# A change to a kernel

A Trainium2 kernel in raw Bass. Each change is traced through the code before it is run; then its result is given, and at the end why.

## The inputs

From the reference program:

~~~python
kernel_name = 'mk_gps_d2_gnn_r16_a26f34'
~~~

The reference program's inputs, by name, type and shape:

~~~text
x: float32 [3125, 256]
src: int32 [100000]
dst: int32 [100000]
edge_weight: float32 [100000]
L0_gnn_W_self: float32 [256, 256]
L0_gnn_W_neighbor: float32 [256, 256]
L0_gnn_bias: float32 [256]
L0_mix_W_qkv: float32 [256, 768]
L0_mix_b_qkv: float32 [768]
L0_mix_W_out: float32 [256, 256]
L0_mix_b_out: float32 [256]
L0_ffn_W1: float32 [256, 1024]
L0_ffn_b1: float32 [1024]
L0_ffn_Wg: float32 [1024, 8]
L0_ffn_bg: float32 [8]
L0_ffn_Wd: float32 [8, 1024, 256]
L0_ffn_bd: float32 [8, 256]
L1_gnn_weight: float32 [256, 256]
L1_gnn_bias: float32 [256]
L1_mix_Wq: float32 [256, 256]
L1_mix_bq: float32 [256]
L1_mix_Wk: float32 [256, 256]
L1_mix_bk: float32 [256]
L1_mix_Wv: float32 [256, 256]
L1_mix_bv: float32 [256]
L1_mix_Wo: float32 [256, 256]
L1_mix_bo: float32 [256]
L1_mix_W1: float32 [256, 1024]
L1_mix_b1: float32 [1024]
L1_mix_W2: float32 [1024, 256]
L1_mix_b2: float32 [256]
L1_mix_ln1_g: float32 [256]
L1_mix_ln1_b: float32 [256]
L1_mix_ln2_g: float32 [256]
L1_mix_ln2_b: float32 [256]
L1_ffn_Wg: float32 [256, 8]
L1_ffn_bg: float32 [8]
L1_ffn_W1: float32 [8, 256, 512]
L1_ffn_b1: float32 [8, 512]
L1_ffn_W2: float32 [8, 512, 256]
L1_ffn_b2: float32 [8, 256]
~~~

## The kernel

This version passes the check below. Parts that the changes do not touch are left out, as marked.

~~~python
import math
from contextlib import ExitStack
import concourse.bass as bass
from concourse import mybir
F32 = mybir.dt.float32
BF16 = mybir.dt.bfloat16
I32 = mybir.dt.int32
ALU = mybir.AluOpType
ACT = mybir.ActivationFunctionType
AX = mybir.AxisListType
N, E, D = 3125, 100000, 256
B = 125
NB = N // B
NT = E // B
KC = D // 128
GS, GR = 6, 6
CH = GS * GR
NTP = NT + CH
MAXCH = -(-NT // CH)
TR, TC = 100, NT // 100
# ... lines 21 to 27 left out
G = 5
NS = NB // G
HALVES = ((0, 3 * B), (3 * B, G * B))
PT = 2 * B
# ... lines 32 to 38 stand in the diff
    eng.wait_ge(sem, n)
    eng.sem_clear(sem)
class Chain:
    def __init__(self, eng, sem):
        self.eng, self.sem, self.n = eng, sem, 0
    def __call__(self, ins):
        ins.then_inc(self.sem, 1)
        self.n += 1
        self.eng.wait_ge(self.sem, self.n)
    def restart(self):
        if self.n:
            self.eng.sem_clear(self.sem)
        self.n = 0
def program(nc, a, out):
    ctx = ExitStack()
    with ctx:
        def sb(name, shape, dt=F32):
            return ctx.enter_context(nc.sbuf_tensor(name, shape, dt))
        def sem(name):
            return ctx.enter_context(nc.semaphore(name))
        def pair(name):
            return [sem(name + "0"), sem(name + "1")]
        banks = [ctx.enter_context(nc.psum_tensor(f"bank{i}", [128, 512], F32)) for i in range(8)]
        ps_agg, ps_kv = banks[0], banks[7]
        ps_t, ps_h, ps_y = banks[1:3], banks[3:5], banks[5:7]
# ... lines 64 to 69 left out
        rows_x = nc.dram_tensor("rows_x", (N, D), F32).ap()
        sorted_in = nc.dram_tensor("sorted_in", (E0 * CAP, D), F32).ap()
        sorted_out = nc.dram_tensor("sorted_out", (ALLP * PT, D), F32).ap()
        tile_min = nc.dram_tensor("tile_min", (TR, TC), F32).ap()
        tile_max = nc.dram_tensor("tile_max", (TR, TC), F32).ap()
        block_lo = nc.dram_tensor("block_lo", (NB, 1), I32).ap()
        block_n = nc.dram_tensor("block_n", (NB, 1), I32).ap()
# ... lines 77 to 90 left out
        src_i = sb("src_i", [B, NTP], I32)
        lo_tab = sb("lo_tab", [1, NB], I32)
        n_tab = sb("n_tab", [1, NB], I32)
        cum_tab = sb("cum_tab", [1, NB + 1], I32)
        cum_f = sb("cum_f", [1, NB + 1])
        n_f = sb("n_f", [1, NB])
        idx_cur = sb("idx_cur", [B, CH], I32)
        dst_cur = sb("dst_cur", [B, CH])
        w_cur = sb("w_cur", [B, CH])
        xg = sb("xg", [B, CH, D + 1])
        oh = sb("oh", [B, CH, B])
        inv_out = sb("inv_out", [B, NB])
        pos_f = sb("pos_f", [B, 2, NB])
        pos_up = sb("pos_up", [B, 2, NB])
# ... lines 105 to 111 stand in the diff
        count = sb("count", [B, E0])
        pair_msk = sb("pair_msk", [B, E0, MAXP])
# ... lines 114 to 116 left out
        before_tab = sb("before_tab", [1, E0], I32)
        tail_tab = sb("tail_tab", [1, E0], I32)
        pair_tab = sb("pair_tab", [1, E0], I32)
# ... lines 120 to 143 left out
        def cut(at, n, parts=B):
            return arena[0:parts, at:at + n]
        row_a = cut(0, 2560).rearrange("p (i n) -> p i n", i=G)
        row_b = cut(2560, 3840).rearrange("p (i n) -> p i n", i=G)
        x1, y, f_out = (cut(n, 1280).rearrange("p (i n) -> p i n", i=G) for n in (6400, 7680, 8960))
        x_in = cut(8960, PT // B * D).rearrange("p (i n) -> p i n", i=2)
        y_out = cut(8960 + PT // B * D, PT // B * D).rearrange("p (i n) -> p i n", i=2)
        t4 = cut(10240, 2500, 128).rearrange("p (k n) -> p k n", k=4)
        ht = cut(12740, 5000, 128).rearrange("p (j n) -> p j n", j=8)
        ek = cut(12740, 2560).rearrange("p (i n) -> p i n", i=G)
# ... lines 154 to 159 stand in the diff
        agg_s = sb("agg_s", [B, G, D + 1])
        kvf = cut(17740, 512, 128)
# ... lines 162 to 170 left out
        blk, blk_i = sb("blk", [NB, 3]), sb("blk_i", [NB, 2], I32)
        st4 = sb("st4", [128, KC, 2])[:, :, :]
        st2 = sb("st2", [128, 2])
        def scratch(rows, at, n):
# ... lines 175 to 184 stand in the diff
        l_x, l_edge, l_w0, l_wh, l_l1, l_c, l_b1 = (
            sem(n) for n in ("x_loaded", "edges_loaded", "w_mix0_loaded", "w_hid0_loaded", "w_layer1_loaded",
                             "w_c_loaded", "b1_loaded"))
        const_full, edge_f_full, edge_ps_full, edge_ps_free = (
            sem(n) for n in ("consts_made", "edges_as_float", "edge_turn_full", "edge_turn_free"))
        minmax_full, minmax_stored, minmax_loaded, tile_iota, scratch_free, tabs_full = (
            sem(n) for n in ("tile_range_made", "tile_range_stored", "tile_range_loaded", "tile_numbers_made",
                             "edge_rows_free", "edge_tables_made"))
        blk_full, blk_stored, blk_loaded, cum_full = (
            sem(n) for n in ("block_range_made", "block_range_stored", "block_range_loaded", "chunk_sums_made"))
        feat0_full, feat0_stored = sem("feat0_made"), sem("feat0_stored")
        deg_full, deg_free, deg_ps_full = pair("degree_onehot_full"), pair("degree_onehot_free"), sem("degree_counted")
        xg_clear, w_prep, w_prep_ps, w_prep2, setup_done = (
            sem(n) for n in ("gather_buffer_clear", "w_prep", "w_prep_ps", "w_prep2", "setup_done"))
        xg_full = [sem(f"rows_full{k}") for k in range(GR)]
        xg_free = [sem(f"rows_free{k}") for k in range(GR)]
        oh_full, oh_free, idx_full = sem("onehot_full"), sem("onehot_free"), sem("indices_full")
        agg_full, agg_free = sem("agg_ps_full"), sem("agg_ps_free")
        t_act, t_free = pair("turned_ps_full"), pair("turned_ps_free")
        h_act, h_dve, h_free = pair("hidden_ps_full"), pair("proj_ps_full"), pair("hidden_ps_free")
        y_dve, y_free = pair("y_ps_full"), pair("y_ps_free")
        ps_full = sem("ps_stage_full")
        t_full = sem("turned_full")
        v_full = sem("vector_stage_full")
        ht_full = pair("hidden_full")
        act_in, act_out = sem("act_in"), sem("act_out")
        sums_full = sem("sums_over_nodes_full")
        k4_full, k4_used = sem("key4_full"), sem("keys_used")
        aggt_free, aggs_ready, aggs_in = sem("agg_rows_stored"), sem("step_aggs_stored"), sem("step_aggs_loaded")
        w_full, w_free = pair("expert_w_full"), pair("expert_w_free")
        xa_in, xa_used = sem("x_rows_loaded"), sem("x_rows_used")
        rowa_full, rowa_free, rowa_in, rowa_used = (
            sem(n) for n in ("row_a_full", "row_a_stored", "row_a_loaded", "row_a_used"))
        rowb_full, rowb_free, rowb_in, rowb_used = (
# ... lines 219 to 226 stand in the diff
            sem(n) for n in ("sorted_rows_loaded", "sorted_rows_used", "results_full", "results_out"))
        fout_full, fout_free = sem("f_out_full"), sem("f_out_stored")
        loop_a_done, loop_b_done, feat1_done = sem("loop_a_done"), sem("loop_b_done"), sem("feat1_done")
        dve_s, act_s = sem("vector_steps"), sem("scalar_steps")
        def rows(ap, s):
            return ap[ds(s * (G * B), G * B), :].rearrange("(i p) d -> p i d", p=B)
        def wview(w):
            return w.rearrange("(c p) n -> p c n", p=128)
# ... lines 235 to 240 stand in the diff
        def flat(ap):
            return ap.rearrange("p a d -> p (a d)")
# ... lines 243 to 245 left out
        def _(sp):
            for s in (rowa_free, rowb_free, fout_free, rowx_free, yout_free, aggt_free):
                sp.sem_inc(s, 16)
            sp.sem_inc(xin_free, 1)
            def sorted_rows(layer):
                sp.wait_ge(routes_full, layer + 1)
                sp.wait_ge(rowx_free, 16)
                sp.wait_ge(scattered, 16 * NB * (1, 3)[layer])
                for e in range(E0):
                    tail = sp.value_load(tail_tab[0:1, e:e + 1], min_val=CAP * e, max_val=CAP * e + N)
                    for i in range(PT // B):
                        sp.dma_start(sorted_in[ds(tail + B * i, B), :], zeros[:, :]).then_inc(tails_stored, 16)
                sp.wait_ge(tails_stored, 16 * E0 * (PT // B) * (layer + 1))
                for e in range(E0):
                    n = sp.value_load(pair_tab[0:1, e:e + 1], min_val=1, max_val=MAXP)
# ... lines 261 to 266 stand in the diff
            sp.dma_start(wqkvs[:, :, 0:3 * D], wview(a["L0_mix_W_qkv"])).then_inc(l_w0, 16)
            sp.dma_start(wqkvs[:, :, 3 * D:4 * D], wview(a["L0_gnn_W_self"])).then_inc(l_w0, 16)
# ... lines 269 to 303 left out
            with sp.Fori(0, NS) as s:
                take(sp, xa_used)
                sp.dma_start(x1, rows(a["x"], s)).then_inc(xa_in, 16)
                sp.dma_start(y, rows(feat0, s)).then_inc(xa_in, 16)
                take(sp, rowa_full)
                sp.dma_start(rows(rows_a, s), row_a).then_inc(rowa_free, 16)
            take(sp, loop_a_done)
            sp.dma_start(b1_col[:, :], a["L0_ffn_b1"].rearrange("(j p) -> p j", p=128)).then_inc(l_b1, 16)
            with sp.Fori(0, NS) as s:
                take(sp, rowa_used)
                sp.dma_start(row_a, rows(rows_a, s)).then_inc(rowa_in, 16)
                take(sp, aggs_ready)
                sp.dma_start(agg_s[:, :, 0:D], rows(agg_rows0, s)).then_inc(rowa_in, 16)
                take(sp, rowx_full)
                sp.dma_start(rows(rows_x, s), x1).then_inc(rowx_free, 16)
            sorted_rows(0)
            with sp.Fori(0, NS) as s:
                take(sp, rowx_used)
                sp.dma_start(x1, rows(rows_x, s)).then_inc(rowx_in, 16)
                take(sp, rowb_full)
                sp.dma_start(rows(rows_b, s), row_b).then_inc(rowb_free, 16)
                take(sp, fout_full)
                sp.dma_start(rows(feat1, s), f_out).then_inc(fout_free, 16)
# ... lines 327 to 337 left out
            with sp.Fori(0, NS) as s:
                take(sp, rowb_used)
                sp.dma_start(row_b, rows(rows_b, s)).then_inc(rowb_in, 16)
                take(sp, rowx_full)
                sp.dma_start(rows(rows_x, s), x1).then_inc(rowx_free, 16)
            with sp.Fori(0, NS) as s:
                take(sp, rowx_used)
                take(sp, rowx_free, 16)
                sp.dma_start(x1, rows(rows_x, s)).then_inc(aggs_in, 16)
                take(sp, aggs_ready)
                sp.dma_start(agg_s[:, :, :], rows(agg_rows1, s)).then_inc(aggs_in, 16)
# ... lines 349 to 360 stand in the diff
            for i, n in enumerate(("dst", "src")):
                pool.dma_start(e_i32[i], a[n].rearrange("(q n) -> q n", q=TR)).then_inc(l_edge, 16)
# ... lines 363 to 369 left out
            pool.iota(region[:, :], [[CAP, E0]], base=0, channel_multiplier=0, allow_small_or_imprecise_dtypes=True)
            pool.iota(pair_at[:, :], [[PT, MAXP]], base=0, channel_multiplier=0, allow_small_or_imprecise_dtypes=True)
# ... lines 372 to 376 left out
            pool.memset(dst_f[:, NT:], -1.0)
            pool.memset(w_f[:, NT:], 0.0)
            chain(pool.memset(src_i[:, NT:], 0))
            chain.restart()
            pool.sem_inc(const_full, 1)
            take(pool, scratch_free)
            pool.iota(t_iot, [[1, NT]], base=0, channel_multiplier=0,
                      allow_small_or_imprecise_dtypes=True).then_inc(tile_iota, 1)
            take(pool, xg_clear)
            chain(pool.memset(xg[:, :, D:D + 1], 1.0))
            chain.restart()
            pool.wait_ge(feat0_stored, 80)
            pool.wait_ge(blk_loaded, 32)
            def gather(b, feat):
                n = pool.value_load(n_tab[0:1, ds(b, 1)], min_val=1, max_val=MAXCH)
                lo = pool.value_load(lo_tab[0:1, ds(b, 1)], min_val=0, max_val=NT - 1)
                with pool.Fori(0, n) as c:
                    t0 = nc.s_assert_within(pool.snap(lo + c * CH), 0, NT - 1,
                                            skip_runtime_bounds_check_because="a block's chunks start inside its span")
                    for k in range(GR):
                        take(pool, xg_free[k])
                        pool.tensor_copy(idx_cur[:, GS * k:GS * k + GS],
                                         src_i[:, ds(t0 + GS * k, GS)]).then_inc(idx_full, 1)
                        take(pool, idx_full)
                        for s in range(GS * k, GS * k + GS):
                            pool.indirect_dma_start(
                                xg[:, s, 0:D], None, feat,
                                bass.IndirectOffsetOnAxis(ap=idx_cur[:, s:s + 1], axis=0)).then_inc(xg_full[k], 16)
# ... lines 405 to 415 left out
            def scatter(n):
                take(pool, pos_full)
                for k in range(n):
                    for i in range(G):
# ... lines 420 to 435 stand in the diff
                expert_w(0, e)
            with pool.Fori(0, NS - 2) as s:
                with pool.Fori(0, AB) as i:
                    gather(s * AB + AA * NS + i, feat0)
                scatter(1)
            with pool.Fori(AA * NS + AB * (NS - 2), NB) as b:
                gather(b, feat0)
            scatter(1)
            scatter(1)
            for e in range(2, E0):
# ... lines 446 to 452 stand in the diff
            with pool.Fori(0, AB * NS + 1) as b:
                gather(b, feat1)
            with pool.Fori(AB * NS + 1, NB) as b:
                gather(b, feat1)
                scatter(2)
            scatter(2)
# ... lines 459 to 466 stand in the diff
                return pe.matmul(o, w, r, start=first, stop=last, skip_group_check=not check)
            def zero(ps, cols, start, stop):
                return mm(ps[:, 0:cols], zero_w[:, :], zero_r[:, 0:cols], start, stop, False)
            def turn(ps, at, src, n=B):
                return pe.transpose(ps[:, at:at + n], src, ident[0:n, 0:n])
            def turn_rows(*srcs):
                for i in range(G):
                    take(pe, t_free[i % 2])
                    for n, src in enumerate(srcs):
                        for c in range(KC):
                            last = turn(ps_t[i % 2], B * (KC * n + c), src[:, i, 128 * c:128 * c + 128])
                    last.then_inc(t_act[i % 2], 1)
            def turned(i):
                pe.wait_ge(t_full, i + 1)
                if i == G - 1:
                    pe.sem_clear(t_full)
            def at(k, i):
                return t4[:, k, B * i:B * i + B]
            pe.wait_ge(const_full, 1)
            for s in xg_free + [oh_free, agg_free] + t_free + h_free + y_free:
# ... lines 487 to 499 left out
            for r in range(KC):
                for c in range(KC):
                    last = turn(ps_y[0], 128 * (KC * r + c), wqkvs[:, r, 2 * D + 128 * c:2 * D + 128 * c + 128], 128)
# ... lines 503 to 508 left out
            for c in range(KC):
                last = mm(ps_t[0][0:B, 0:D], bv_rows[:, c, :], wo[:, c, :], c == 0, c == KC - 1)
            last.then_inc(w_prep_ps, 1)
            take(pe, setup_done)
            def aggregate(b, cols, before):
                first = pe.value_load(cum_tab[0:1, ds(b, 1)], min_val=0, max_val=MAXCH * NB)
                n = pe.value_load(n_tab[0:1, ds(b, 1)], min_val=1, max_val=MAXCH)
                take(pe, agg_free)
                zero(ps_agg, cols, True, False)
                with pe.Fori(0, n) as c:
                    take(pe, oh_full)
                    landed = pe.snap((before + first + c + 1) * (16 * GS))
                    for k in range(GR):
                        pe.wait_ge(xg_full[k], landed)
                        for s in range(GS * k, GS * k + GS):
                            last = mm(ps_agg[0:B, 0:cols], oh[:, s, :], xg[:, s, 0:cols], False, False, False)
# ... lines 525 to 527 left out
            def degrees():
                for j in range(2):
                    take(pe, deg_full[j])
                    for t in range(DT):
                        last = mm(ps_kv[0:B, 0:NB], oh_lo[j][:, t, :], oh_hi[j][:, t, :], False, False, False)
                    last.then_inc(deg_free[j], 1)
            def hidden(w, slot, k0=0):
                for j in range(w.shape[2] // 128):
                    for half, (lo, hi) in enumerate(HALVES):
                        take(pe, h_free[half])
                        for c in range(KC):
                            last = mm(ps_h[half][:, 0:hi - lo], w[:, c, 128 * j:128 * j + 128], t4[:, c, lo:hi],
                                      c == 0, c == KC - 1)
                        last.then_inc(h_act[half], 1)
            def gates(lhs, n):
                take(pe, t_free[0])
                for i in range(G):
                    for j in range(n):
                        last = mm(ps_t[0][0:B, 8 * i:8 * i + 8], lhs(j, i), wg[:, j, :], j == 0, j == n - 1)
                last.then_inc(ps_full, 1)
            def ranks():
                take(pe, v_full)
                take(pe, t_free[0])
                for i in range(G):
                    o = ps_t[0][0:B, E0 * i:E0 * i + E0]
# ... lines 553 to 555 left out
                for i in range(G):
# ... lines 557 to 573 stand in the diff
                            for c in range(KC):
# ... lines 575 to 580 stand in the diff
                            for j in range(n):
# ... lines 582 to 587 stand in the diff
            with pe.Fori(0, NS) as s:
# ... lines 589 to 603 left out
                take(pe, t_free[0])
                for c in range(KC):
                    for i in range(G):
                        last = mm(ps_t[0][:, c:c + 1], ek[:, i, D + 128 * c:D + 128 * c + 128], ones[0:B, 0:1],
                                  i == 0, i == G - 1)
                last.then_inc(ps_full, 1)
                for i in range(G):
                    for c in range(KC):
                        last = mm(ps_kv[:, D * c:D * c + D], ek[:, i, 128 * c:128 * c + 128], f_out[:, i, :],
# ... lines 613 to 618 left out
            for r in range(KC):
                for c in range(KC):
                    last = turn(ps_y[0], 128 * (KC * r + c), kvf[:, D * r + 128 * c:D * r + 128 * c + 128], 128)
# ... lines 622 to 632 left out
            def layer0(s, more):
# ... lines 634 to 640 stand in the diff
                    turned(i)
                    take(pe, y_free[i % 2])
# ... lines 643 to 649 stand in the diff
                    turned(i)
# ... lines 651 to 660 stand in the diff
                for i in range(G):
# ... lines 662 to 676 left out
            with pe.Fori(0, NS - 2) as s:
                layer0(s, AB)
            layer0(NS - 2, AB - 1)
# ... lines 680 to 683 left out
            with pe.Fori(0, NS):
# ... lines 685 to 687 left out
            pe.wait_ge(l_c, 16 * 14)
# ... lines 689 to 694 stand in the diff
                    turned(i)
                    take(pe, h_free[i % 2])
# ... lines 697 to 703 stand in the diff
                    turned(i)
                    take(pe, y_free[i % 2])
# ... lines 706 to 725 stand in the diff
                for i in range(G):
# ... lines 727 to 739 left out
            with pe.Fori(0, NS) as s:
                mixer(s)
            with pe.Fori(AB * NS, NB - 2) as b:
# ... lines 743 to 747 left out
        def _(act):
            chain = Chain(act, act_s)
            def copy_turned(n):
                for i in range(G):
                    take(act, t_act[i % 2])
                    chain(act.activation(t4[:, 0:n, B * i:B * i + B],
                                         ps_t[i % 2][:, 0:n * B].rearrange("p (k n) -> p k n", k=n), ACT.Copy))
                    act.sem_inc(t_free[i % 2], 1)
                    act.sem_inc(t_full, 1)
                chain.restart()
# ... lines 758 to 763 left out
            def units(slot, n, b, func):
# ... lines 765 to 772 left out
                act.sem_inc(ht_full[slot // 4], 1)
                chain.restart()
            def keep_aggregate(b, ap):
# ... lines 776 to 778 left out
                chain(act.activation(agg_t[:, 0:cols], ps_agg[0:B, 0:cols], ACT.Copy))
                act.sem_inc(agg_free, 1)
                act.dma_start(ap[ds(b * B, B), :], agg_t[:, 0:cols]).then_inc(aggt_free, 16)
                chain.restart()
            def step_ready():
                take(act, aggt_free, 16)
# ... lines 785 to 810 stand in the diff
                        act.dma_start(sorted_out[ds(pair * PT, PT), :].rearrange("(i p) d -> p i d", p=B),
                                      y_out).then_inc(yout_free, 16)
                        chain.restart()
            root(rs_all[:, :])
            with act.Fori(0, NS) as s:
                copy_turned(2)
# ... lines 817 to 827 left out
                chain.restart()
# ... lines 829 to 832 left out
            step_ready()
            root(st2[:, 0:2])
            act.wait_ge(l_b1, 16)
            def layer0(s, more):
# ... lines 837 to 851 stand in the diff
                copy_turned(2)
                exp(ek[:, :, :])
            with act.Fori(0, NS - 2) as s:
                layer0(s, AB)
            layer0(NS - 2, AB - 1)
# ... lines 857 to 859 left out
            with act.Fori(0, NS):
                project1()
            act.wait_ge(l_c, 16 * 14)
            act.wait_ge(l_l1, 16 * 7)
# ... lines 864 to 879 stand in the diff
                exp(row_a[:, :, D:2 * D])
# ... lines 881 to 883 left out
                if more:
                    step_ready()
                copy_turned(2)
            with act.Fori(0, NS) as s:
                mixer(s)
            step_ready()
            with act.Fori(AB * NS, NB - 2) as b:
# ... lines 891 to 895 left out
        def _(dve):
# ... lines 897 to 931 left out
            with dve.Fori(0, NS) as s:
                for i in range(G):
                    last = dve.bn_stats(bn6[:, i, :], flat(x_big[:, ds(s * G + i, 1), :]))
# ... lines 935 to 938 left out
                chain(dve.tensor_copy(mv_all[:, ds(s * G, G), :], mv[:, :, :]))
                chain.restart()
# ... lines 941 to 943 left out
            chain.restart()
            with dve.Fori(0, NB) as b:
                ts(flat(x_big[:, ds(b, 1), :]), flat(x_big[:, ds(b, 1), :]), flat(mv_all[:, ds(b, 1), 0:1]),
# ... lines 947 to 1048 left out
            with dve.Fori(0, NS) as s:
# ... lines 1050 to 1084 left out
                dve.sem_inc(t_free[0], 1)
# ... lines 1086 to 1112 left out
            chain(ts(src_hi, src_hi, big, -big, ALU.add, ALU.add))
            chain(stt(out=src_lo, in0=src_hi, scalar=-float(B), in1=src_lo, op0=ALU.mult, op1=ALU.add))
            for j in range(2):
                dve.sem_inc(deg_free[j], 1)
            chain.restart()
            def degrees(t0):
                for j in range(2):
                    take(dve, deg_free[j])
                    for o, dig, n in ((oh_lo[j], src_lo, B), (oh_hi[j], src_hi, NB)):
                        last = tt(o, iota[:, 0:n].unsqueeze(1).to_broadcast([B, DT, n]),
                                  dig[:, ds(t0 + j * DT, DT)].unsqueeze(2).to_broadcast([B, DT, n]), ALU.is_equal)
                    last.then_inc(deg_full[j], 1)
            def positions(s, masks):
                take(dve, ps_full)
                pr = ps_t[0][0:B, 0:E0 * G].rearrange("p (i e) -> p i e", i=G)
                chain(tt(lg[:, :, :], pr, cnt[:, :].unsqueeze(1).to_broadcast([B, G, E0]), ALU.add))
                chain(tt(cnt[:, :], cnt[:, :], ps_t[0][0:B, E0 * G:E0 * G + E0], ALU.add))
                dve.sem_inc(t_free[0], 1)
# ... lines 1131 to 1135 left out
                chain(dve.tensor_copy(pos_f[:, 0:n, ds(s * G, G)], st[:, 4:4 + n, :]))
                dve.sem_inc(pos_full, 1)
            def routes(n):
# ... lines 1139 to 1152 left out
                chain(ts(shift[:, 1:E0], pairs_f[:, 0:E0 - 1], float(PT), -float(CAP), ALU.mult, ALU.add))
# ... lines 1154 to 1160 left out
                chain(dve.tensor_copy(pos_tab[:, 0:n, :], pos_out[:, 0:n, :]))
            def experts(layer):
                for e in range(E0):
                    trips = dve.value_load(pair_tab[0:1, e:e + 1], min_val=1, max_val=MAXP)
                    dve.wait_ge(w_full[e % 2], loads(layer, e))
                    chain.restart()
                    with dve.Fori(0, trips):
# ... lines 1168 to 1176 left out
                        chain.restart()
                    dve.sem_inc(w_free[e % 2], 1)
# ... lines 1179 to 1202 stand in the diff
                dve.sem_inc(t_free[0], 1)
                chain(dve.tensor_reduce(st[:, 1, :], lg[:, :, :], AX.X, ALU.max))
# ... lines 1205 to 1212 left out
                chain(tt(lu[:, :, :], lt[:, :, :], gate[:, :, :], ALU.mult))
                chain(dve.tensor_reduce(st[:, 0, :], lu[:, :, :], AX.X, ALU.add))
# ... lines 1215 to 1222 stand in the diff
                dve.tensor_copy(p_cur[:, 0:1], ones[0:B, 0:1])
            def project1(s):
                landed = dve.snap((s + 1) * (16 * G))
                take(dve, rowx_in, 16)
# ... lines 1227 to 1238 stand in the diff
                take(dve, fout_free, 16)
                iv = inv_out[:, ds(s * G, G)].unsqueeze(2).to_broadcast([B, G, D])
                chain(tt(f_out, row_b[:, :, D:2 * D], iv, ALU.mult))
                dve.sem_inc(fout_full, 1)
                dve.memset(v1[:, :, :, 128:129], 1.0)
                for i in range(G):
                    take(dve, h_dve[i % 2])
                    tt(row_a[:, i, :], ps_h[i % 2][0:B, :], bias1[:, 0:512], ALU.add).then_inc(h_free[i % 2], 1)
# ... lines 1247 to 1253 left out
                chain(ts(ek, row_a, 0.0, None, ALU.min))
                dve.sem_inc(act_in, 1)
                take(dve, act_out)
                chain(stt(out=row_b[:, :, 2 * D:3 * D], in0=row_a[:, :, 0:D], scalar=0.0, in1=ek[:, :, 0:D],
                          op0=ALU.max, op1=ALU.add))
                dve.sem_inc(rowb_full, 1)
                chain(stt(out=ek[:, :, 0:D], in0=row_a[:, :, D:2 * D], scalar=0.0, in1=ek[:, :, D:2 * D],
# ... lines 1261 to 1263 left out
                chain.restart()
            with dve.Fori(0, NS - 2) as s:
                layer0(s, AB)
            layer0(NS - 2, AB - 1)
# ... lines 1268 to 1271 left out
            chain(dve.reciprocal(inv_out[:, :], inv_out[:, :]))
            routes(1)
# ... lines 1274 to 1280 stand in the diff
            take(dve, fout_free, 16)
            dve.sem_inc(feat1_done, 1)
            dve.sem_inc(loop_b_done, 1)
            dve.sem_inc(rowb_used, 1)
            dve.sem_inc(fout_free, 16)
# ... lines 1286 to 1292 left out
            chain.restart()
            dve.wait_ge(l_c, 16 * 14)
# ... lines 1295 to 1303 stand in the diff
                    chain(ts(lt[:, i, :].rearrange("p (c h) -> p c h", c=KC), num[:, :, 128:132], 1e-6, None, ALU.add))
                    chain(dve.reciprocal(lt[:, i, :], lt[:, i, :]))
# ... lines 1306 to 1313 left out
                dve.sem_inc(v_full, 1)
                hots(1)
# ... lines 1316 to 1324 stand in the diff
                norm(y, y, bc[:, 5, :], bc[:, 6, :])
                chain(tt(x1, y, row_b[:, :, 0:D], ALU.add))
                dve.sem_inc(rowx_full, 1)
                dve.sem_inc(rowb_used, 1)
                chain.restart()
            def graph(s, aggs):
# ... lines 1331 to 1338 left out
                each(lambda i: tt(row_a[:, i, 0:D], ps_y[i % 2][0:B, 0:D], bc[:, 0, :], ALU.add), y_dve, y_free)
                chain(ts(row_a[:, :, D:2 * D], row_a[:, :, 0:D], 0.0, None, ALU.min))
# ... lines 1341 to 1344 left out
                chain(stt(out=row_a[:, :, 0:D], in0=row_a[:, :, 0:D], scalar=0.0, in1=row_a[:, :, D:2 * D],
                          op0=ALU.max, op1=ALU.add))
                chain(stt(out=x1, in0=row_a[:, :, 0:D], scalar=-1.0, in1=x1, op0=ALU.add, op1=ALU.add))
                dve.sem_inc(rowx_full, 1)
                landed = s * (32 * G) + 16 * NB
                dve.wait_ge(scattered, landed if isinstance(s, int) else dve.snap(landed))
                dve.tensor_copy(p_cur[:, 0:1], ones[0:B, 0:1])
                norm(y, x1)
                dve.sem_inc(v_full, 1)
                dve.sem_inc(rowx_used, 1)
                take(dve, ps_full)
                pg = ps_t[0][0:B, 0:8 * G].rearrange("p (i e) -> p i e", i=G)
                chain(tt(lg[:, :, :], pg, bg_bc[:, :].unsqueeze(1).to_broadcast([B, G, 8]), ALU.add))
                dve.sem_inc(t_free[0], 1)
# ... lines 1359 to 1364 left out
                chain.restart()
            with dve.Fori(0, NS) as s:
                mixer(s)
            dve.sem_inc(rowx_used, 1)
            with dve.Fori(0, NS - 2) as s:
                graph(s, (s + AB * NS,))
            graph(NS - 2, (NB - 2, NB - 1))
            graph(NS - 1, ())
# ... lines 1373 to 1389 stand in the diff
L1_mix_b1 L1_mix_W2 L1_mix_b2 L1_mix_ln1_g L1_mix_ln1_b L1_mix_ln2_g L1_mix_ln2_b L1_ffn_Wg L1_ffn_bg
L1_ffn_W1 L1_ffn_b1 L1_ffn_W2 L1_ffn_b2""".split()
# ... lines 1392 to 1405 left out
~~~

## The check

Each version is built for the chip and then run in the instruction-level simulator with its race detector on. The run must end, and the outputs must be finite and agree with the reference within bounds. A version can fail by a data race, a semaphore race, a deadlock, NaN or inf, wrong values, a read of memory that it has not written, or a refusal by the build. The simulator fills memory that was never written with NaN and refuses most reads of bytes that still belong to an earlier tile.

## Change 1, to the kernel above

~~~diff
--- before.py
+++ after.py
@@ -32,7 +32,7 @@
 MAXP = -(-N // PT)
 CAP = N + PT
 ALLP = 2 * N // PT + E0
-DT = 16
+DT = 20
 AA, AB = 2, 4
 ds = bass.ds
 def take(eng, sem, n=1):
@@ -105,7 +105,7 @@
         pos_out = sb("pos_out", [B, 2, NB])
         pos_tab = sb("pos_tab", [B, 2, NB], I32)
         pos_cur = sb("pos_cur", [B, 2, G], I32)
-        pos_get = sb("pos_get", [B, 2, G], I32)
+        pos_get = [sb(f"pos_get{j}", [B, 2, G], I32) for j in range(2)]
         p_tab = sb("p_tab", [B, NB])
         p_cur = sb("p_cur", [B, G])
         cnt = sb("cnt", [B, E0])
@@ -154,6 +154,8 @@
         v1 = cut(15300, G * 258).rearrange("p (i c n) -> p i c n", i=G, c=2)
         t4f = cut(12740, 512, 128)
         bv_rows = cut(13252, 250, 128).rearrange("p (c n) -> p c n", c=2)
+        sums = [(x1, y, row_a[:, :, 0:D], f_out),
+                tuple(xg[:, G * k:G * k + G, 0:D] for k in range(4))]
         x_big = cut(0, 6400).rearrange("p (b d) -> p b d", b=NB)
         agg_t = sb("agg_t", [B, D + 1])
         b_tmp = agg_t[:, 0:D]
@@ -175,10 +177,10 @@
             return xg[0:rows, at:at + n, :].rearrange("p a b -> p (a b)")
         e_i32 = [scratch(TR, 4 * i, 4)[:, 0:TC * B].bitcast(I32) for i in range(2)]
         e_f32 = [scratch(TR, 8 + 4 * i, 4)[:, 0:TC * B] for i in range(3)]
-        src_hi, src_lo = cut(2560, NT), cut(2560 + NT, NT)
-        oh_lo = [cut(2560 + 2 * NT + i * (DT * B // 2), DT * B // 2).bitcast(BF16)
+        src_hi, src_lo = cut(8960, NT), cut(2560, NT)
+        oh_lo = [cut(2560 + NT + i * (DT * B // 2), DT * B // 2).bitcast(BF16)
                  .rearrange("p (t l) -> p t l", t=DT) for i in range(2)]
-        oh_hi = [cut(8960 + i * (DT * NB // 2), DT * NB // 2).bitcast(BF16)
+        oh_hi = [cut(18300 + i * (DT * NB // 2), DT * NB // 2).bitcast(BF16)
                  .rearrange("p (t l) -> p t l", t=DT) for i in range(2)]
         range_t = scratch(NB, 0, 16)
         t_min, t_max, t_msk, t_val, t_iot = (range_t[:, NT * i:NT * i + NT] for i in range(5))
@@ -219,8 +221,9 @@
             sem(n) for n in ("row_b_full", "row_b_stored", "row_b_loaded", "row_b_used"))
         rowx_full, rowx_free, rowx_in, rowx_used = (
             sem(n) for n in ("resid_full", "resid_stored", "resid_loaded", "resid_used"))
-        pos_full, scattered, got, got_used = (
-            sem(n) for n in ("positions_made", "rows_scattered", "results_gathered", "results_used"))
+        pos_full, scattered = sem("positions_made"), sem("rows_scattered")
+        got, got_used, sum_in = pair("results_gathered"), pair("results_used"), pair("sum_rows_loaded")
+        sum_full, sum_free = pair("sum_full"), pair("sum_stored")
         routes_full, tails_stored, sorted_done, out_filled = (
             sem(n) for n in ("routes_made", "tails_stored", "results_stored", "results_filled"))
         xin_full, xin_free, yout_full, yout_free = (
@@ -235,6 +238,8 @@
         def row(v, p=B):
             return v.partition_broadcast(p)
         def pair_rows(ap, e, t):
+            if isinstance(t, int):
+                return ap[t * PT + e * CAP:t * PT + e * CAP + PT, :].rearrange("(i p) d -> p i d", p=B)
             return ap[ds(t * PT + e * CAP, PT), :].rearrange("(i p) d -> p i d", p=B)
         def loads(layer, e):
             return 16 * (2, 3)[layer] * (e // 2 + 1) + 16 * 2 * (E0 // 2) * layer
@@ -261,6 +266,8 @@
                     with sp.Fori(0, n) as t:
                         take(sp, xin_free)
                         sp.dma_start(x_in, pair_rows(sorted_in, e, t)).then_inc(xin_full, 16)
+                take(sp, xin_free)
+                sp.dma_start(x_in, pair_rows(sorted_in, 0, 0)).then_inc(xin_full, 16)
             xv = a["x"].rearrange("(b p) d -> p b d", p=B)
             for i in range(5):
                 sp.dma_start(x_big[:, 5 * i:5 * i + 5, :], xv[:, 5 * i:5 * i + 5, :]).then_inc(l_x, 16)
@@ -349,12 +356,23 @@
                 take(sp, rowx_full)
                 sp.dma_start(rows(rows_x, s), x1).then_inc(rowx_free, 16)
             sorted_rows(1)
-            with sp.Fori(0, NS) as s:
-                take(sp, rowx_used)
-                sp.dma_start(x1, rows(rows_x, s)).then_inc(rowx_in, 16)
-                take(sp, fout_full)
-                sp.dma_start(rows(out, s), f_out).then_inc(fout_free, 16)
-            sp.wait_ge(fout_free, 16)
+            def sum_step(s, j):
+                if not (isinstance(s, int) and s < 2):
+                    take(sp, sum_full[j])
+                    sp.dma_start(rows(out, s - 2), sums[j][3]).then_inc(sum_free[j], 16)
+                sp.dma_start(sums[j][0], rows(rows_x, s)).then_inc(sum_in[j], 16)
+            take(sp, rowx_used)
+            for j in range(2):
+                sum_step(j, j)
+            with sp.Fori(1, NS // 2) as p:
+                for j in range(2):
+                    sum_step(p * 2 + j, j)
+            sum_step(NS - 1, 0)
+            for j, s in ((1, NS - 2), (0, NS - 1)):
+                take(sp, sum_full[j])
+                sp.dma_start(rows(out, s), sums[j][3]).then_inc(sum_free[j], 16)
+            for j in range(2):
+                sp.wait_ge(sum_free[j], 16)
         @block.gpsimd
         def _(pool):
             chain = Chain(pool, idx_full)
@@ -420,16 +438,16 @@
                         pool.indirect_dma_start(
                             sorted_in, bass.IndirectOffsetOnAxis(ap=pos_cur[:, k, i:i + 1], axis=0),
                             y[:, i, :], None).then_inc(scattered, 16)
-            def collect(s, dsts):
-                take(pool, got_used)
+            def collect(s, j, dsts):
+                take(pool, got_used[j])
                 n = len(dsts)
-                chain(pool.tensor_copy(pos_get[:, 0:n, :], pos_tab[:, 0:n, ds(s * G, G)]))
+                chain(pool.tensor_copy(pos_get[j][:, 0:n, :], pos_tab[:, 0:n, ds(s * G, G)]))
                 chain.restart()
                 for k, dst in enumerate(dsts):
                     for i in range(G):
                         pool.indirect_dma_start(
                             dst[:, i, :], None, sorted_out,
-                            bass.IndirectOffsetOnAxis(ap=pos_get[:, k, i:i + 1], axis=0)).then_inc(got, 16)
+                            bass.IndirectOffsetOnAxis(ap=pos_get[j][:, k, i:i + 1], axis=0)).then_inc(got[j], 16)
             with pool.Fori(0, AA * NS) as b:
                 gather(b, feat0)
             for e in range(2):
@@ -446,7 +464,7 @@
                 expert_w(0, e)
             take(pool, sorted_done)
             with pool.Fori(0, NS) as s:
-                collect(s, (y,))
+                collect(s, 0, (y,))
             for e in range(2):
                 expert_w(1, e)
             take(pool, feat1_done)
@@ -459,8 +477,10 @@
             for e in range(2, E1):
                 expert_w(1, e)
             take(pool, sorted_done)
-            with pool.Fori(0, NS) as s:
-                collect(s, (y, row_a[:, :, 0:D]))
+            with pool.Fori(0, NS // 2) as p:
+                for j in range(2):
+                    collect(p * 2 + j, j, sums[j][1:3])
+            collect(NS - 1, 0, sums[0][1:3])
         @block.tensor
         def _(pe):
             def mm(o, w, r, first, last, check=True):
@@ -557,17 +577,19 @@
                     last = mm(ps_t[0][0:B, E0 * G:E0 * G + E0], ones[0:B, :], gate[:, i, :], i == 0, i == G - 1)
                 last.then_inc(ps_full, 1)
             def experts(layer, w1, w2, n):
+                def turn_pair():
+                    take(pe, xin_full, 16)
+                    take(pe, t_free[0])
+                    for c in range(KC):
+                        for i in range(2):
+                            last = turn(ps_t[0], PT * c + B * i, x_in[:, i, 128 * c:128 * c + 128])
+                    last.then_inc(t_act[0], 1)
                 pe.wait_ge(routes_full, layer + 1)
+                turn_pair()
                 for e in range(E0):
                     trips = pe.value_load(pair_tab[0:1, e:e + 1], min_val=1, max_val=MAXP)
                     pe.wait_ge(w_full[e % 2], loads(layer, e))
                     with pe.Fori(0, trips):
-                        take(pe, xin_full, 16)
-                        take(pe, t_free[0])
-                        for c in range(KC):
-                            for i in range(2):
-                                last = turn(ps_t[0], PT * c + B * i, x_in[:, i, 128 * c:128 * c + 128])
-                        last.then_inc(t_act[0], 1)
                         take(pe, t_full)
                         for j in range(n):
                             take(pe, h_free[j % 2])
@@ -575,6 +597,7 @@
                                 last = mm(ps_h[j % 2][:, 0:PT], w1(e)[:, c, 128 * j:128 * j + 128], t4[:, c, 0:PT],
                                           c == 0, c == KC - 1)
                             last.then_inc(h_act[j % 2], 1)
+                        turn_pair()
                         take(pe, ht_full[0])
                         for i in range(2):
                             take(pe, y_free[i])
@@ -582,6 +605,7 @@
                                 last = mm(ps_y[i][0:B, 0:D], ht[:, j, B * i:B * i + B], w2(e)[:, j, :],
                                           j == 0, j == n - 1)
                             last.then_inc(y_dve[i], 1)
+                take(pe, t_full)
             take(pe, cum_full)
             zero(ps_kv, 512, True, False)
             zero(ps_agg, 2, True, True)
@@ -634,7 +658,9 @@
                 def agg(i):
                     if i < more:
                         aggregate(s * AB + AA * NS + i, D, 0)
-                    degrees()
+                    if more:
+                        degrees()
+                agg(0)
                 take(pe, v_full)
                 turn_rows(agg_s, row_a[:, :, D:2 * D])
                 for i in range(G):
@@ -643,7 +669,7 @@
                     for k, w in enumerate((wn, wn, kvo, kvo)):
                         last = mm(ps_y[i % 2][0:B, 0:D], at(k, i), w[:, k % 2, :], k == 0, k == 3)
                     last.then_inc(y_dve[i % 2], 1)
-                agg(0)
+                agg(1)
                 take(pe, v_full)
                 turn_rows(y)
                 for i in range(G):
@@ -651,10 +677,11 @@
                 hidden(w_h, 0)
                 take(pe, ht_full[0])
                 gates(lambda j, i: ht[:, j, B * i:B * i + B], J0)
-                agg(1)
+                agg(2)
                 ranks()
-                for i in range(2, G):
-                    agg(i)
+                agg(3)
+                if more:
+                    degrees()
             def project1():
                 take(pe, v_full)
                 turn_rows(row_b[:, :, D:2 * D])
@@ -689,6 +716,7 @@
             def mixer(s):
                 def agg(i):
                     aggregate(s * AB + i, D + 1, total)
+                agg(0)
                 take(pe, v_full)
                 turn_rows(row_b[:, :, 2 * D:3 * D])
                 for i in range(G):
@@ -697,7 +725,7 @@
                     for c in range(KC):
                         last = mm(ps_h[i % 2][0:B, 132 * c:132 * c + 132], at(c, i), kvd[:, c, :], True, True)
                     last.then_inc(h_dve[i % 2], 1)
-                agg(0)
+                agg(1)
                 take(pe, v_full)
                 turn_rows(y)
                 for i in range(G):
@@ -706,20 +734,19 @@
                     for c in range(KC):
                         last = mm(ps_y[i % 2][0:B, 0:D], at(c, i), wo[:, c, :], c == 0, c == 1)
                     last.then_inc(y_dve[i % 2], 1)
-                agg(1)
+                agg(2)
                 take(pe, v_full)
                 turn_rows(x1)
                 for i in range(G):
                     turned(i)
                 hidden(w_h, 0)
-                agg(2)
+                agg(3)
                 take(pe, ht_full[0])
                 for i in range(G):
                     take(pe, y_free[i % 2])
                     for j in range(JF):
                         last = mm(ps_y[i % 2][0:B, 0:D], ht[:, j, B * i:B * i + B], w2m[:, j, :], j == 0, j == JF - 1)
                     last.then_inc(y_dve[i % 2], 1)
-                agg(3)
             def graph(aggs):
                 take(pe, v_full)
                 turn_rows(agg_s)
@@ -785,26 +812,30 @@
                 act.sem_inc(aggt_free, 16)
                 act.sem_inc(aggs_ready, 1)
             def experts(layer, n, b):
+                def copy_pair():
+                    take(act, t_act[0])
+                    act.sem_inc(xin_free, 1)
+                    chain(act.activation(t4[:, 0:KC, 0:PT], ps_t[0][:, 0:KC * PT].rearrange("p (k n) -> p k n", k=KC),
+                                         ACT.Copy))
+                    act.sem_inc(t_free[0], 1)
+                    act.sem_inc(t_full, 1)
                 act.wait_ge(routes_full, layer + 1)
                 act.wait_ge(out_filled, 16 * (ALLP // 3))
+                copy_pair()
+                chain.restart()
                 for e in range(E0):
                     trips = act.value_load(pair_tab[0:1, e:e + 1], min_val=1, max_val=MAXP)
                     first = act.value_load(before_tab[0:1, e:e + 1], min_val=e, max_val=ALLP - E0 + e)
                     with act.Fori(0, trips) as t:
-                        take(act, t_act[0])
-                        act.sem_inc(xin_free, 1)
-                        chain(act.activation(t4[:, 0:KC, 0:PT], ps_t[0][:, 0:KC * PT].rearrange("p (k n) -> p k n", k=KC),
-                                             ACT.Copy))
-                        act.sem_inc(t_free[0], 1)
-                        act.sem_inc(t_full, 1)
                         for j in range(n):
                             take(act, h_act[j % 2])
                             last = act.activation(ht[:, j, 0:PT], ps_h[j % 2][:, 0:PT], ACT.Gelu, bias=b(e, j))
                             if j < n - 1:
                                 last.then_inc(h_free[j % 2], 1)
                         chain(last)
+                        act.sem_inc(ht_full[0], 1)
                         act.sem_inc(h_free[(n - 1) % 2], 1)
-                        act.sem_inc(ht_full[0], 1)
+                        copy_pair()
                         take(act, yout_full)
                         pair = nc.s_assert_within(act.snap(first + t), 0, ALLP - 1,
                                                   skip_runtime_bounds_check_because="ALLP pairs hold all rows")
@@ -837,15 +868,18 @@
                 def agg(i):
                     if i < more:
                         keep_aggregate(s * AB + AA * NS + i, agg_rows0)
+                agg(0)
                 copy_turned(4)
-                agg(0)
                 root(sd[:, :])
+                agg(1)
+                if more == AB:
+                    step_ready()
                 copy_turned(2)
                 units(0, J0, lambda j: b1_col[:, j:j + 1], ACT.Gelu)
                 exp(lt[:, :, :])
-                for i in range(1, AB):
-                    agg(i)
-                if more:
+                agg(2)
+                agg(3)
+                if 0 < more < AB:
                     step_ready()
             def project1():
                 root(sd[:, :])
@@ -864,16 +898,16 @@
             def mixer(s):
                 def agg(i):
                     keep_aggregate(s * AB + i, agg_rows1)
-                copy_turned(2)
                 agg(0)
                 copy_turned(2)
                 agg(1)
+                copy_turned(2)
                 root(sd[:, :])
+                agg(2)
                 copy_turned(2)
                 units(0, JF, lambda j: b1_col[:, j:j + 1], ACT.Relu)
-                agg(2)
+                agg(3)
                 root(sd[:, :])
-                agg(3)
             def graph(aggs, more):
                 root(sd[:, :])
                 copy_turned(2)
@@ -1179,24 +1213,26 @@
                 take(dve, yout_free, 16)
                 dve.sem_inc(yout_free, 16)
                 dve.sem_inc(sorted_done, 1)
-                dve.sem_inc(got_used, 1)
+                dve.sem_inc(got_used[0], 1)
                 dve.sem_inc(rowx_used, 1)
             def layer0(s, more):
                 def hots(i):
                     if i < more:
                         onehots(s * AB + AA * NS + i, True)
-                    degrees(s * (NT // NS) + i * (2 * DT))
+                    if more:
+                        degrees(s * (10 * DT) + i * (2 * DT))
+                hots(0)
                 take(dve, rowa_in, 32)
                 dve.sem_inc(v_full, 1)
-                hots(0)
                 take(dve, rowx_free, 16)
                 each(lambda i: tt(x1[:, i, :], ps_y[i % 2][0:B, 0:D], row_a[:, i, 0:D], ALU.add), y_dve, y_free)
                 dve.sem_inc(rowx_full, 1)
                 if not isinstance(s, int) or s < NS - 1:
                     dve.sem_inc(rowa_used, 1)
+                hots(1)
                 norm(y, x1)
                 dve.sem_inc(v_full, 1)
-                hots(1)
+                hots(2)
                 take(dve, ps_full)
                 pg = ps_t[0][0:B, 0:8 * G].rearrange("p (i e) -> p i e", i=G)
                 chain(tt(lg[:, :, :], pg, bg_bc[:, :].unsqueeze(1).to_broadcast([B, G, 8]), ALU.add))
@@ -1215,8 +1251,9 @@
                 chain(dve.tensor_copy(p_tab[:, ds(s * G, G)], st[:, 0, :]))
                 chain(dve.tensor_copy(lu[:, :, :], gate[:, :, :]))
                 positions(s, (lu[:, :, :],))
-                for i in range(2, G):
-                    hots(i)
+                hots(3)
+                if more:
+                    degrees(s * (10 * DT) + 4 * (2 * DT))
                 chain.restart()
                 landed = (s + 1) * (16 * G)
                 dve.wait_ge(scattered, landed if isinstance(s, int) else dve.snap(landed))
@@ -1227,12 +1264,12 @@
                 take(dve, rowb_free, 16)
                 x2 = row_b[:, :, 0:D]
                 chain(dve.tensor_copy(p_cur[:, :], p_tab[:, ds(s * G, G)]))
-                dve.wait_ge(got, landed)
+                dve.wait_ge(got[0], landed)
                 for i in range(G):
                     last = stt(out=x2[:, i, :], in0=y[:, i, :], scalar=p_cur[:, i:i + 1], in1=x1[:, i, :],
                                op0=ALU.mult, op1=ALU.add)
                 chain(last)
-                dve.sem_inc(got_used, 1)
+                dve.sem_inc(got_used[0], 1)
                 dve.sem_inc(rowx_used, 1)
                 norm(row_b[:, :, D:2 * D], x2)
                 dve.sem_inc(v_full, 1)
@@ -1274,7 +1311,7 @@
             experts(0)
             with dve.Fori(0, NS) as s:
                 project1(s)
-            take(dve, got_used)
+            take(dve, got_used[0])
             take(dve, rowx_used)
             take(dve, sums_full)
             take(dve, rowb_free, 16)
@@ -1295,9 +1332,9 @@
             def mixer(s):
                 def hots(i):
                     onehots(s * AB + i, False)
+                hots(0)
                 take(dve, rowb_in, 16)
                 dve.sem_inc(v_full, 1)
-                hots(0)
                 for i in range(G):
                     take(dve, h_dve[i % 2])
                     num = ps_h[i % 2][0:B, 0:264].rearrange("p (c n) -> p c n", c=KC)
@@ -1316,9 +1353,9 @@
                 take(dve, rowx_free, 16)
                 each(lambda i: tt(x1[:, i, :], ps_y[i % 2][0:B, 0:D], row_b[:, i, D:2 * D], ALU.add), y_dve, y_free)
                 chain(tt(x1, x1, across(bc[:, 1, :]), ALU.add))
+                hots(2)
                 norm(x1, x1, bc[:, 3, :], bc[:, 4, :])
                 dve.sem_inc(v_full, 1)
-                hots(2)
                 hots(3)
                 each(lambda i: tt(y[:, i, :], ps_y[i % 2][0:B, 0:D], x1[:, i, :], ALU.add), y_dve, y_free)
                 chain(tt(y, y, across(bc[:, 2, :]), ALU.add))
@@ -1373,17 +1410,26 @@
             take(dve, rowx_used)
             routes(2)
             experts(1)
-            with dve.Fori(0, NS) as s:
-                landed = dve.snap((s + 1) * (32 * G) + 16 * NB)
-                take(dve, rowx_in, 16)
-                take(dve, fout_free, 16)
-                dve.wait_ge(got, landed)
-                chain(tt(f_out, x1, y, ALU.add))
-                chain(tt(f_out, f_out, row_a[:, :, 0:D], ALU.add))
-                dve.sem_inc(fout_full, 1)
-                dve.sem_inc(got_used, 1)
-                dve.sem_inc(rowx_used, 1)
+            dve.sem_inc(got_used[1], 1)
+            def sum_step(p, j, first, last):
+                resid, one, two, o = sums[j]
+                take(dve, sum_in[j], 16)
+                if not first:
+                    take(dve, sum_free[j], 16)
+                landed = (p + 1) * (32 * G) + (16 * NB if j == 0 else 0)
+                dve.wait_ge(got[j], landed if isinstance(p, int) else dve.snap(landed))
+                chain(tt(o, resid, one, ALU.add))
+                chain(tt(o, o, two, ALU.add))
+                dve.sem_inc(sum_full[j], 1)
+                if not last:
+                    dve.sem_inc(got_used[j], 1)
                 chain.restart()
+            for j in range(2):
+                sum_step(0, j, True, False)
+            with dve.Fori(1, NS // 2) as p:
+                for j in range(2):
+                    sum_step(p, j, False, False)
+            sum_step(NS // 2, 0, False, True)
 _NAMES = """x src dst edge_weight L0_gnn_W_self L0_gnn_W_neighbor L0_gnn_bias L0_mix_W_qkv L0_mix_b_qkv
 L0_mix_W_out L0_mix_b_out L0_ffn_W1 L0_ffn_b1 L0_ffn_Wg L0_ffn_bg L0_ffn_Wd L0_ffn_bd L1_gnn_weight
 L1_gnn_bias L1_mix_Wq L1_mix_bq L1_mix_Wk L1_mix_bk L1_mix_Wv L1_mix_bv L1_mix_Wo L1_mix_bo L1_mix_W1
~~~

### Trace

1. Hunks in order.
   - `DT` 16→20; `pos_get` becomes two tensors.
   - `sums` names two buffer sets: `x1, y, row_a, f_out` and four slices of `xg`.
   - `src_hi`, `src_lo`, `oh_lo` and `oh_hi` move in the arena.
   - `got`, `got_used`, `sum_in`, `sum_full` and `sum_free` are pairs; `pair_rows` gains an int path.
   - SP adds one `x_in` load per layer and a two-slot final sum; `collect` gets a slot.
   - PE and ACT prefetch the next pair in `experts`.
   - `layer0` and `mixer` reorder aggregates on PE, ACT and DVE; degrees run five times in steps with `more`.
   - DVE gets the matching final sum.

2. Degree coverage. NT=800. One `degrees` call covers 2·20=40 tiles. PE calls it in agg(0..3) and once more, so 5 calls give 200 tiles. DVE starts at `s * (10 * DT)` plus 0, 40, 80, 120, 160. Steps 0..3 have `more` of 4, 4, 4, 3, and they cover 0..799; the last slice is 780..799. The call sits outside `if i < more`, so step 3 still makes five. Both engines agree.

3. Arena. `src_lo` is 2560..3360. `oh_lo` is 3360 + 2·1250 = 5860, inside row_b's 6400. `src_hi` is 8960..9760, inside f_out. `oh_hi` is 18300..18800, above `kvf`, which ends at 18252. Does the arena reach 18800, and does another cut live there? Those lines are left out. The first write of `src_hi` is also left out, so its order against PE's last `f_out` read in loop A cannot be read here. In layer0 itself nothing printed touches f_out, and `x_in` at 8960 is loaded only after `routes_full`, which follows all degree work.

4. Aggregate readiness in layer 0. Ten blocks (0..9) precede the loop. Step 0 adds 10..13, and `step_ready` now comes after agg(1). At step s blocks through 10+4s+1 are stored, and step s+1 reads through 5(s+1)+4.
   - s=0: 11 against 9. s=1: 15 against 14. s=2: 19 against 19.
   - s=3 has `more`=3, signals at its end, and has stored 24 against 24.

   Can `aggs_ready` be incremented before SP clears the previous one? ACT passes `copy_turned(4)` first. That needs PE's turn of `agg_s`, then `v_full`, then `rowa_in` 32, whose second DMA follows SP's take. The order holds. SP reloads `agg_s` only after `rowa_used`, which follows the `y_dve` waits, so PE's reads are finished.

5. layer0 deadlock test.
   - PE: agg(0), turn, y, agg(1), turn, hidden, gates, agg(2), ranks, agg(3).
   - DVE: hots(0), v_full, y sums, hots(1), norm, v_full, hots(2), ps_full, positions, hots(3).
   - ACT: agg(0), copy, root, agg(1), copy, units, exp, agg(2), agg(3).

   Does DVE's hots(1), now ahead of norm, starve ACT's `root`? PE agg(1) needs only `agg_free` from ACT's agg(0), already given, so hots(1) drains, norm follows, and root proceeds. PE agg(2) uses the `agg_free` of ACT's agg(1), which precedes exp. Agg(3) uses that of agg(2), reached after DVE has passed `ps_full`. There is no cycle.

6. mixer. hots(2) before norm needs PE agg(2), hence the `agg_free` of ACT agg(1), which comes before `root`. PE agg(3) now precedes `take(pe, ht_full[0])`; ACT has run agg(2) and finishes units independently, and one `ht_full` increment simply stays until taken. DVE hots(3) precedes its y sums, and PE supplies y after agg(3). This closes.

7. Expert prefetch. Let T be the number of pairs. SP performs T+1 takes of `xin_free`, which starts at 1, and ACT gives T+1 increments, leaving 1 for layer 1. PE takes `xin_full` T+1 times and `t_full` T times in the loop plus once at the end. Does ACT's copy overwrite `t4` while PE's hidden matmuls read it? The copy waits `t_act[0]`, raised by a transpose issued after them. The Trainium skill's tensor-engine page says matmuls complete in program order, so those reads are done. Next-trip writes of `ht` wait on `h_act` raised after the y matmuls.

8. The spare load reads rows 0..249 of sorted_in, which the scatter plus 250 tail zeros cover, so no byte is unwritten. `x_in` shares bytes with `f_out`. Project1 and the final sum write f_out after DVE's last `y_dve`, whose matmul is issued after the spare `turn_pair`. That pair waited `xin_full` 16. The order holds. The layer 1 scatter into sorted_in follows `sorted_done`, after the same point.

9. ACT chain counts. The prologue copy is followed by `restart`. In a trip, chain(last) is 1 and copy_pair is 2, and restart ends the trip. `take` clears of `t_full`, `t_act[0]` and `xin_free` each precede the event that permits the next increment.

10. Final sum counts. got[0] enters layer 1 at 25·16=400=16·NB. Each collect issues 10 DMAs, 160. Slot 0 waits 560, 720, 880 for p=0, 1, 2; slot 1 waits 160, 320. Pool collects slots 0,1,0,1,0, matching DVE. `got_used[0]` gets 1 from experts and `got_used[1]` the separate increment. A new collect in a slot needs DVE's increment after both chained adds, so `one` and `two` are free and each `got` wait covers every DMA issued on it. The DMA page warns about sharing a semaphore between transfers in flight; here the full total of the slot is awaited.

11. Stores. Slot 0 stores steps 0, 2, 4 and slot 1 stores 1, 3. DVE takes `sum_free[0]` twice and `sum_free[1]` once, leaving exactly 16 in each for SP's last waits. `resid` reload follows `take(sp, sum_full[j])`. The dropped `fout_free` take loses nothing, since DVE took the last feat1 store earlier. `y_out`'s last store is awaited through `yout_free` 16.

12. `xg` as slot 1. Slices 0:5, 5:10, 10:15, 15:20 of 36, columns 0:256, match the rows' shape [125,5,256]. SP writes after `rowx_used` and Pool after `sorted_done`; both follow DVE's last `y_dve`, which comes after all PE aggregate matmuls that waited for `xg_full`. DVE operands are all SBUF.

13. Weighing. No printed line yields a fault. The riskiest new access is the write of `f_out` over the spare `x_in` load, closed by the `y_dve` increment after `turn_pair`; the tightest count is block 19 at step 2, which is met. What remains is the arena end and the first `src_hi` write, in left-out lines. The forecast is that the version passes.

Verdict before the run: it passes the check (chance of passing: 84 in 100).

### Result

The version passed the check.

## Why change 1 passed

A near version failed with a data race:

~~~text
RaceCondition: Single-core race (core 0)
WRITE(pos_get) without proper synchronization with prior op READ(pos_get) that updates results_gathered0 to 416, but this WRITE only waited on results_gathered0 >= 400.
Prior Instruction I-2436 :  PL DMACopy out=[dt.float32@arena_set+7680:[[19020, 125], [1, 256]]] in=[dt.float32@sorted_out_set:[[256, 8250], [1, 256]], dt.int32@pos_get_set:[[10, 125], [1, 1]], R[Pool_last_index_2434]] queue=qPoolDynamic mode=Copy oob_is_err=True cce_op=AluOpType.bypass single_packet=False ant_dge_precooked=False  update:S[results_gathered0]+=16
[cut]
~~~

From that version to this one:

~~~diff
--- before.py
+++ after.py
@@ -106,5 +106,5 @@
         pos_tab = sb("pos_tab", [B, 2, NB], I32)
         pos_cur = sb("pos_cur", [B, 2, G], I32)
-        pos_get = sb("pos_get", [B, 2, G], I32)
+        pos_get = [sb(f"pos_get{j}", [B, 2, G], I32) for j in range(2)]
         p_tab = sb("p_tab", [B, NB])
         p_cur = sb("p_cur", [B, G])
@@ -442,5 +442,5 @@
                 take(pool, got_used[j])
                 n = len(dsts)
-                chain(pool.tensor_copy(pos_get[:, 0:n, :], pos_tab[:, 0:n, ds(s * G, G)]))
+                chain(pool.tensor_copy(pos_get[j][:, 0:n, :], pos_tab[:, 0:n, ds(s * G, G)]))
                 chain.restart()
                 for k, dst in enumerate(dsts):
@@ -448,5 +448,5 @@
                         pool.indirect_dma_start(
                             dst[:, i, :], None, sorted_out,
-                            bass.IndirectOffsetOnAxis(ap=pos_get[:, k, i:i + 1], axis=0)).then_inc(got[j], 16)
+                            bass.IndirectOffsetOnAxis(ap=pos_get[j][:, k, i:i + 1], axis=0)).then_inc(got[j], 16)
             with pool.Fori(0, AA * NS) as b:
                 gather(b, feat0)
~~~

The final sum is now two deep. Pool runs `collect(p * 2 + j, j, sums[j][1:3])` after `take(pool, got_used[j])`, and `experts(1)` is followed by `dve.sem_inc(got_used[1], 1)`. Slot 1 can therefore start while slot 0's gathers are in flight. Those gathers also read their row numbers from `pos_get`.

With one `pos_get`, slot 1's `tensor_copy` overwrites indices that slot 0 may still read. The near version's message shows this. The prior gather goes to `arena_set+7680`, which is `y`, slot 0's buffer, and raises `results_gathered0` to 416. Layer 0 left that semaphore at 25·16 = 400, so this is the first gather of layer 1. The write had waited only for 400. The message does not print the writing instruction; it is likely slot 1's first copy.

Here `pos_get[j]` is written only after `got_used[j]`. The first raise of each slot comes from DVE after the experts, when no gather that reads `pos_get[j]` is in flight. Each later raise follows `dve.wait_ge(got[j], landed)`, at 560 and 720 for slot 0 and 160 and 320 for slot 1; the last step, at 880, raises nothing. Every earlier reader of the same tensor has then completed. In the passing kernel the single `got_used`, raised after the single `got` wait, protected the single buffer.

The deciding rule comes from the message: a compute instruction's write needs proper synchronization with the DMA that reads those bytes, in this kernel through a wait for that DMA's completion count. The DMA page agrees that the full count is what shows completion.

The trace in hindsight. The forecast was right. Step 10 decided the final sum: its counts 400, 560, 720, 880 and 160, 320 recount correctly, and its chain through `got_used[j]` is the one that protects `pos_get[j]`. It applied that chain only to `one` and `two`; the index buffer, where the near version broke, is named in step 1 and never tested.

Step 13 is false in "the tightest count is block 19 at step 2": step 3 is equally tight, 24 stored against 24 needed.

Step 3 left the arena end and the first `src_hi` write to left-out lines. The near version's message prints an arena row of 19020, above 18800, and the pass settles both for this checker. A chip run is not run.

To carry over. When a DMA pipeline goes from one slot to two with a semaphore per slot, check the index buffer that the gathers read as well as the data buffers. Its rewrite must wait for the slot whose gathers last read it.
